# A change to a kernel

A Trainium2 kernel in Tile for eight cores. Each change is traced through the code before it is run; then its result is given, and at the end why.

## The inputs

From the reference program:

~~~python
kernel_name = 'mk_seq_postln_d1_jaxref_r4_a0f94d'
_drawn_inputs = setup_float32
def setup_float32(seed: int=0):
    np.random.seed(seed)
    _w = jnp.asarray
    def _L0_attn_setup():
        import math
        import jax, jax.numpy as jnp
        import numpy as np
        D = 256
        NH = 16
        DH = D // NH
        def _rope(q, k, base=10000.0):
            half = q.shape[-1] // 2
            freqs = jnp.arange(half, dtype=q.dtype) / half
            theta = 1.0 / base ** freqs
            t = jnp.arange(q.shape[-2], dtype=q.dtype)
            ang = t[:, None] * theta[None, :]
            cos = jnp.cos(ang)[None, None, :, :]
            sin = jnp.sin(ang)[None, None, :, :]
            def rot(x):
                x1, x2 = (x[..., :half], x[..., half:])
                return jnp.concatenate([x1 * cos - x2 * sin, x1 * sin + x2 * cos], axis=-1)
            return (rot(q), rot(k))
        key = jax.random.key(0)
        k1, k2, k3 = jax.random.split(key, 3)
        x = jax.random.normal(k1, (2, 512, D), dtype=jnp.float32)
        s = 1.0 / math.sqrt(D)
        W_qkv = jax.random.normal(k2, (D, 3 * D), dtype=jnp.float32) * s
        W_o = jax.random.normal(k3, (D, D), dtype=jnp.float32) * s
        return {'x': x, 'W_qkv': W_qkv, 'W_o': W_o}
    _L0_attn_in = _L0_attn_setup()
    def _L0_ffn_setup():
        import jax, jax.numpy as jnp
        import numpy as np
        IN_DIM = 256
        OUT_DIM = 256
        NUM_EXPERTS = 8
        TOP_K = 2
        key = jax.random.key(0)
        ks = jax.random.split(key, 5)
        s = 1.0 / np.sqrt(IN_DIM)
        x = jax.random.normal(ks[0], (4, 512, IN_DIM), dtype=jnp.float32)
        Wg = jax.random.uniform(ks[1], (IN_DIM, NUM_EXPERTS), jnp.float32, -s, s)
        bg = jnp.zeros((NUM_EXPERTS,), jnp.float32)
        We = jax.random.uniform(ks[2], (NUM_EXPERTS, OUT_DIM, IN_DIM), jnp.float32, -s, s)
        be = jax.random.uniform(ks[3], (NUM_EXPERTS, OUT_DIM), jnp.float32, -s, s)
        return {'x': x, 'Wg': Wg, 'bg': bg, 'We': We, 'be': be}
    _L0_ffn_in = _L0_ffn_setup()
    _d = {'L0_attn_x': _L0_attn_in['x'], 'L0_attn_W_qkv': _L0_attn_in['W_qkv'], 'L0_attn_W_o': _L0_attn_in['W_o'], 'L0_ffn_Wg': _L0_ffn_in['Wg'], 'L0_ffn_bg': _L0_ffn_in['bg'], 'L0_ffn_We': _L0_ffn_in['We'], 'L0_ffn_be': _L0_ffn_in['be']}
    _x0 = _d['L0_attn_x']
    _d['L0_attn_x'] = jax.random.normal(jax.random.fold_in(jax.random.key(0), 1), (16, 1024, 256), dtype=_x0.dtype)
    del _x0
    return _d
def setup_float32(seed=0):
    import zlib
    import numpy as np
    out = dict(_drawn_inputs(seed))
    spreads = {'L0_ffn_bg': (0.0, 0.1)}
    factors = {}
    for name, (base, spread) in spreads.items():
        noise = np.random.default_rng([zlib.crc32(name.encode()), seed]).standard_normal(out[name].shape)
        drawn = base * np.exp(spread * noise) if base else spread * noise
        out[name] = jnp.asarray(drawn.astype(out[name].dtype))
    for name, factor in factors.items():
        out[name] = (out[name] * factor).astype(out[name].dtype)
    return out
def setup_inputs():
    return {k: jnp.asarray(v).astype(jnp.bfloat16) for k, v in setup_float32(0).items()}
~~~

## The kernel

This version passes the check below.

~~~python
import numpy as np
import ml_dtypes
import concourse.bass as bass
import concourse.tile as tile
from concourse import mybir
from concourse.mybir import ActivationFunctionType as AF
from concourse.mybir import AluOpType as ALU
BF = mybir.dt.bfloat16
F32 = mybir.dt.float32
NB, T, D, NH, NE = 2, 1024, 256, 16, 8
NT = T // 128
ET = mybir.EngineType
ORDERED = {ET.PE, ET.DVE, ET.Activation, ET.Pool}
def input_shard_spec():
    return {"L0_attn_x": (("core_a", "core_b", "hbm"), None, None)}
def _const_table():
    p = np.arange(128)
    d = p % 16
    theta = 1.0 / (10000.0 ** ((d % 8) / 8.0))
    ang = np.arange(T)[None, :] * theta[:, None]
    cos = np.cos(ang)
    sin = np.where(d < 8, -1.0, 1.0)[:, None] * np.sin(ang)
    ident = np.eye(128)
    ix = np.zeros((128, 2, 136))
    ix[:, 0, 0:128] = ident
    ix[:, 1, 8:136] = ident
    small = np.concatenate([ident, ix.reshape(128, -1)], axis=1)
    even = ((p // 16) % 2 == 0).astype(np.float64)
    msk = np.stack([even, 1.0 - even], axis=1)
    return (
        np.concatenate([small, msk], axis=1).astype(ml_dtypes.bfloat16),
        np.concatenate([cos, sin], axis=1).astype(ml_dtypes.bfloat16),
    )
def kernel(tc, ins, outs):
    nc = tc.nc
    x_in, wqkv_in, wo_in = ins["L0_attn_x"], ins["L0_attn_W_qkv"], ins["L0_attn_W_o"]
    wg_in, bg_in, we_in, be_in = ins["L0_ffn_Wg"], ins["L0_ffn_bg"], ins["L0_ffn_We"], ins["L0_ffn_be"]
    out = outs[0]
    small_np, cs_np = _const_table()
    small_d = nc.inline_tensor(small_np, name="small_consts")
    cs_d = nc.inline_tensor(cs_np, name="rope_consts")
    PSUM = bass.MemoryType.PSUM
    with (
        tc.tile_pool(name="const", bufs=1) as cp,
        tc.tile_pool(name="work", bufs=5) as wp,
        tc.tile_pool(name="probs", bufs=32) as pp,
        tc.tile_pool(name="dram", bufs=1, space=bass.MemoryType.DRAM) as dp,
        tc.tile_pool(name="ps_s", bufs=3, space=PSUM) as ps_s,
        tc.tile_pool(name="ps_m", bufs=2, space=PSUM) as ps_m,
    ):
        wq = cp.tile([128, 2, 768], BF, name="wqkv")
        wsw = cp.tile([128, 2, 512], BF, name="wsw")
        sm = cp.tile([128, 128 + 272 + 2], BF, name="sm")
        cs = cp.tile([128, 2, T], BF, name="cs")
        wox = cp.tile([128, 2, 264], BF, name="wox")
        wo = cp.tile([128, 2, 256], BF, name="wo")
        wg = cp.tile([128, 2, NE], BF, name="wg")
        be = cp.tile([NE, D], BF, name="be")
        bgr = cp.tile([1, NE], BF, name="bgr")
        weT = cp.tile([128, 2, NE, D], BF, name="weT")
        xv = [x_in[b].rearrange("(t p) d -> p t d", p=128) for b in range(NB)]
        xs = {}
        for b, c in ((0, 0), (0, 1), (0, 2), (0, 3), (1, 0), (1, 1), (1, 2), (1, 3)):
            if c % 2 == 0:
                xt = pp.tile([128, 2, 2, D], BF, tag="p", name="x")
            xs[b, c] = xt[:, c % 2]
        we_nat = [pp.tile([128, 2, 2, D], BF, tag="p", name="we") for _ in range(4)]
        nc.sync.dma_start(out=xs[0, 0], in_=xv[0][:, 0:2, :])
        nc.scalar.dma_start(out=wq[:], in_=wqkv_in[:, :].rearrange("(k p) o -> p k o", p=128))
        nc.sync.dma_start(out=sm[:], in_=small_d[:, :])
        nc.scalar.dma_start(out=cs[:], in_=cs_d[:, :].rearrange("p (c t) -> p c t", c=2))
        for c in range(1, 4):
            nc.sync.dma_start(out=xs[0, c], in_=xv[0][:, 2 * c : 2 * c + 2, :])
        nc.sync.dma_start(out=wo[:], in_=wo_in[:, :].rearrange("(k p) o -> p k o", p=128))
        nc.sync.dma_start(out=wg[:], in_=wg_in[:, :].rearrange("(k p) e -> p k e", p=128))
        nc.sync.dma_start(out=be[:], in_=be_in[:, :])
        nc.sync.dma_start(out=bgr[:], in_=bg_in[:].unsqueeze(0))
        wev = we_in[:, :, :].rearrange("e (c p) i -> p e c i", p=128)
        for i in range(4):
            nc.sync.dma_start(out=we_nat[i][:], in_=wev[:, 2 * i : 2 * i + 2, :, :])
        for c in range(4):
            nc.sync.dma_start(out=xs[1, c], in_=xv[1][:, 2 * c : 2 * c + 2, :])
        ident = sm[:, 0:128]
        ix = sm[:, 128:400].rearrange("p (k o) -> p k o", k=2)
        mskb = sm[:, 400:402]
        msk = cp.tile([128, 2], F32, name="msk")
        neg1 = cp.tile([128, 128], BF, name="neg1")
        warm = cp.tile([128, 1], F32, name="warm")
        mhalf = cp.tile([128, 1], F32, name="mhalf")
        gs = cp.tile([128, 2, NE], F32, name="gs")
        nc.gpsimd.memset(neg1[:], -1.0)
        nc.gpsimd.memset(mhalf[:], -0.5)
        nc.vector.memset(warm[:], 0.0)
        nc.scalar.activation(warm[:], warm[:], AF.Exp)
        xT = [cp.tile([128, 2, T], BF, name=f"xT{b}") for b in range(NB)]
        qT = [cp.tile([128, 2, T], BF, name=f"qT{b}") for b in range(NB)]
        kM = [[cp.tile([128, 2, T], BF, name=f"k{m}{b}") for m in range(2)] for b in range(NB)]
        va = [cp.tile([128, NT, NH, 17], BF, name=f"va{b}") for b in range(NB)]
        for b in range(NB):
            nc.gpsimd.memset(va[b][:, :, :, 16:17], 1.0)
        rden = cp.tile([128, NB * NT, NH], F32, name="rden")
        obuf = cp.tile([128, NB * NT, D], BF, name="obuf")
        every = dp.tile([8, NB * NT, 128, D], BF, name="every")
        wv = wq[:, :, 0:512].rearrange("p k (h s d) -> p k h s d", s=2, d=8)
        sv = wsw[:].rearrange("p k (h s d) -> p k h s d", s=2, d=8)
        for k in range(2):
            nc.vector.tensor_copy(sv[:, k, :, 0, :], wv[:, k, :, 1, :])
            nc.vector.tensor_copy(sv[:, k, :, 1, :], wv[:, k, :, 0, :])
        nc.vector.tensor_copy(msk[:], mskb)
        def mtile(shape, dtype, name):
            return ps_m.tile(shape, dtype, tag="m", name=name)
        def rstd(dst, mv):
            nc.vector.tensor_scalar(out=dst[:], in0=mv[:, 1:2], scalar1=1e-5, scalar2=None, op0=ALU.add)
            nc.gpsimd.tensor_tensor(out=dst[:], in0=dst[:], in1=mhalf[:], op=ALU.pow)
        def qkv(b, c):
            early = b == 0 and c == 0
            eng = nc.vector if early else nc.gpsimd
            sl = slice(c * 256, (c + 1) * 256)
            yield 270, 330, 0
            tp = mtile([128, 2, 256], BF, "tp")
            for i in range(2):
                for k in range(2):
                    nc.tensor.transpose(tp[:, k, i * 128 : (i + 1) * 128], xs[b, c][:, i, k * 128 : (k + 1) * 128], ident)
            if early:
                nc.scalar.copy(xT[b][:, :, sl], tp[:])
            else:
                nc.vector.tensor_copy(xT[b][:, :, sl], tp[:])
            yield 530, 600, 1
            for g in range(2):
                for s in range(2):
                    ps = mtile([128, 2, 256], F32, "ab")
                    col = s * 256 + g * 128
                    for v, w in ((0, wq), (1, wsw)):
                        for k in range(2):
                            nc.tensor.matmul(ps[:, v, :], lhsT=w[:, k, col : col + 128], rhs=xT[b][:, k, sl], start=k == 0, stop=k == 1)
                    tt = wp.tile([128, 2, 256], BF, tag="rt", name="rt", bufs=3)
                    nc.vector.tensor_tensor(out=tt[:], in0=ps[:], in1=cs[:, :, sl], op=ALU.mult)
                    if s == 0:
                        eng.tensor_tensor(out=qT[b][:, g, sl], in0=tt[:, 0, :], in1=tt[:, 1, :], op=ALU.add)
                    else:
                        kr = wp.tile([128, 256], BF, tag="kr", name="kr", bufs=3)
                        eng.tensor_tensor(out=kr[:], in0=tt[:, 0, :], in1=tt[:, 1, :], op=ALU.add)
                        for m in range(2):
                            eng.tensor_scalar(out=kM[b][m][:, g, sl], in0=kr[:], scalar1=msk[:, m : m + 1], scalar2=None, op0=ALU.mult)
                    yield 530, 600, 0
            ps = mtile([128, 2, 256], F32, "vp")
            for i in range(2):
                t = 2 * c + i
                for k in range(2):
                    nc.tensor.matmul(ps[:, i, :], lhsT=xT[b][:, k, t * 128 : (t + 1) * 128], rhs=wq[:, k, 512:768], start=k == 0, stop=k == 1)
            nc.vector.tensor_copy(va[b][:, 2 * c : 2 * c + 2, :, 0:16], ps[:].rearrange("p i (h d) -> p i h d", d=16))
        def prep():
            for e in range(NE):
                yield 270, 330, 0
                tp = mtile([128, 2, 256], BF, "wt")
                for oc in range(2):
                    for k in range(2):
                        nc.tensor.transpose(tp[:, k, oc * 128 : (oc + 1) * 128], we_nat[e // 2][:, e % 2, oc, k * 128 : (k + 1) * 128], ident)
                nc.vector.tensor_copy(weT[:, :, e, :], tp[:])
        def prep_gate():
            yield 270, 700, 0
            woT = wp.tile([128, 2, 256], BF, name="woT", bufs=1)
            tp = mtile([128, 2, 256], BF, "wt")
            for oc in range(2):
                for k in range(2):
                    nc.tensor.transpose(tp[:, oc, k * 128 : (k + 1) * 128], wo[:, k, oc * 128 : (oc + 1) * 128], ident)
            nc.vector.tensor_copy(woT[:], tp[:])
            nc.vector.tensor_copy(wox[:, :, 0:128], wo[:, :, 0:128])
            nc.vector.tensor_copy(wox[:, :, 136:264], wo[:, :, 128:256])
            nc.vector.tensor_copy(ix[:, 0, 128:136], wg[:, 0, :])
            nc.vector.tensor_copy(ix[:, 1, 0:8], wg[:, 1, :])
            yield 110, 80, 1
            ps = mtile([128, 2, 2, NE], F32, "gp")
            for k in range(2):
                for oc in range(2):
                    nc.tensor.matmul(ps[:, 0, k, :], lhsT=woT[:, oc, k * 128 : (k + 1) * 128], rhs=wg[:, oc, :], start=oc == 0, stop=oc == 1)
            nc.vector.tensor_copy(wox[:, :, 128:136], ps[:, 0])
            yield 80, 80, 0
            ps = mtile([128, 2, NE], F32, "gp2")
            for k in range(2):
                nc.tensor.matmul(ps[:, 0, :], lhsT=neg1[:], rhs=wg[:, k, :], start=k == 0, stop=k == 1)
            nc.tensor.matmul(ps[:, 1, :], lhsT=neg1[0:1, :], rhs=bgr[0:1, :], start=True, stop=True)
            nc.vector.tensor_copy(gs[:], ps[:])
        def pv_work(b, t, P):
            yield 18 * (t + 1), 0, 0
            while longs[0]:
                yield 18 * (t + 1), 0, 1
            pv = mtile([128, NH, 17], F32, "pv")
            longs[0] += 1
            for hi, h in enumerate([0, 1, 2, 3, 8, 9, 10, 11, 4, 5, 6, 7, 12, 13, 14, 15]):
                g, j, par = h // 8, (h % 8) // 2, h % 2
                for kb in range(t + 1):
                    nc.tensor.matmul(pv[:, h, :], lhsT=P[kb][j // 2][:, j % 2, g * 2 + par, :], rhs=va[b][:, kb, h, :], start=kb == 0, stop=kb == t)
                if hi < NH - 1:
                    yield 18 * (t + 1), 0 if hi < NH - 2 else 630, 0
            bt = b * NT + t
            nc.vector.reciprocal(rden[:, bt, :], pv[:, :, 16])
            ybf = wp.tile([128, NH, 16], BF, name="ybf", bufs=8)
            nc.vector.tensor_tensor(out=ybf[:], in0=pv[:, :, 0:16], in1=rden[:, bt, :].unsqueeze(2).to_broadcast([128, NH, 16]), op=ALU.mult)
            longs[0] -= 1
            add(posts, post_work(b, t, ybf), 1)
        def post_work(b, t, ybf):
            bt = b * NT + t
            yield 140, 200, 0
            yf = ybf[:].rearrange("p h d -> p (h d)")
            tp = mtile([128, 2, 128], BF, "yt")
            for k in range(2):
                nc.tensor.transpose(tp[:, k, :], yf[:, k * 128 : (k + 1) * 128], ident)
            yT = wp.tile([128, 2, 128], BF, name="yT")
            nc.vector.tensor_copy(yT[:], tp[:])
            yield 420, 350, 1
            r = mtile([128, 264], F32, "r")
            tsl = slice(t * 128, (t + 1) * 128)
            for k in range(2):
                nc.tensor.matmul(r[:, k * 128 : k * 128 + 136], lhsT=xT[b][:, k, tsl], rhs=ix[:, k, :], start=k == 0, stop=False, skip_group_check=True)
            for k in range(2):
                nc.tensor.matmul(r[:], lhsT=yT[:, k, :], rhs=wox[:, k, :], start=False, stop=k == 1, skip_group_check=True)
            rb = wp.tile([128, 264], F32, name="rb")
            nc.vector.tensor_copy(rb[:], r[:])
            yield 0, 410, 0
            st = wp.tile([128, 2, 6], F32, name="st")
            mv = wp.tile([128, 2], F32, name="mv")
            rs = wp.tile([128, 1], F32, name="rs")
            nc.vector.bn_stats(st[:, 0, :], rb[:, 0:128])
            nc.vector.bn_stats(st[:, 1, :], rb[:, 136:264])
            yield 0, 100, 0
            nc.vector.bn_aggr(mv[:], st[:])
            yield 0, 100, 0
            rstd(rs, mv)
            x1 = wp.tile([128, 256], BF, name="x1")
            for k in range(2):
                nc.gpsimd.tensor_scalar(out=x1[:, k * 128 : (k + 1) * 128], in0=rb[:, k * 136 : k * 136 + 128], scalar1=mv[:, 0:1], scalar2=rs[:], op0=ALU.subtract, op1=ALU.mult)
            yield 0, 140, 0
            lg = wp.tile([128, NE], F32, name="lg")
            nc.vector.scalar_tensor_tensor(out=lg[:], in0=gs[:, 0, :], scalar=mv[:, 0:1], in1=rb[:, 128:136], op0=ALU.mult, op1=ALU.add)
            yield 0, 140, 1
            nc.vector.scalar_tensor_tensor(out=lg[:], in0=lg[:], scalar=rs[:], in1=gs[:, 1, :], op0=ALU.mult, op1=ALU.subtract)
            yield 0, 100, 0
            m8 = wp.tile([128, 8], F32, name="m8")
            nc.vector.max(m8[:], lg[:])
            yield 0, 100, 0
            nm = wp.tile([128, 1], F32, name="nm")
            nc.vector.tensor_scalar(out=nm[:], in0=m8[:, 0:1], scalar1=-1.0, scalar2=None, op0=ALU.mult)
            ge = wp.tile([128, NE], F32, name="ge")
            nc.scalar.activation(ge[:], lg[:], AF.Exp, bias=nm[:], scale=1.0)
            yield 0, 140, 1
            gsum = wp.tile([128, 1], F32, name="gsum")
            gw = wp.tile([128, NE], F32, name="gw")
            nc.vector.scalar_tensor_tensor(out=gw[:], in0=lg[:], scalar=m8[:, 1:2], in1=ge[:], op0=ALU.is_ge, op1=ALU.mult, accum_out=gsum[:])
            yield 0, 100, 0
            nc.vector.reciprocal(gsum[:], gsum[:])
            yield 0, 140, 0
            gb = wp.tile([128, NE], BF, name="gb")
            nc.vector.tensor_scalar(out=gb[:], in0=gw[:], scalar1=gsum[:], scalar2=None, op0=ALU.mult)
            yield 210, 330, 1
            x1p = mtile([128, 3, 128], BF, "x1p")
            for k in range(2):
                nc.tensor.transpose(x1p[:, k, :], x1[:, k * 128 : (k + 1) * 128], ident)
            nc.tensor.transpose(x1p[0:NE, 2, :], gb[:], ident)
            gT = wp.tile([NE, 128], BF, name="gT")
            nc.vector.tensor_copy(gT[:], x1p[0:NE, 2, :])
            x1T = wp.tile([128, 2, 128], BF, name="x1T")
            nc.vector.tensor_copy(x1T[:], x1p[:, 0:2, :])
            gd = dp.tile([NE, 128], BF, name=f"gd{bt}", tag=f"gd{bt}")
            nc.sync.dma_start(out=gd[:], in_=gT[:])
            G = wp.tile([128, NE, 128], BF, name="G")
            nc.sync.dma_start(out=G[:], in_=gd[:].unsqueeze(0).to_broadcast([128, NE, 128]))
            yield 0, 335, 4
            xg = wp.tile([128, NE, 2, 128], BF, name="xg", bufs=4)
            def scale(i):
                nc.vector.tensor_tensor(
                    out=xg[:, 2 * i : 2 * i + 2],
                    in0=x1T[:].unsqueeze(1).to_broadcast([128, 2, 2, 128]),
                    in1=G[:, 2 * i : 2 * i + 2, :].unsqueeze(2).to_broadcast([128, 2, 2, 128]),
                    op=ALU.mult,
                )
            scale(0)
            yield 0, 335, 0
            scale(1)
            yield 560, 335, 1
            finish_gen(prep_box[0])
            while longs[0]:
                yield 560, 335, 1
            yp = mtile([128, 256], F32, "yp")
            longs[0] += 1
            nc.tensor.matmul(yp[:], lhsT=gT[:], rhs=be[:], start=True, stop=False, skip_group_check=True)
            for k in range(2):
                nc.tensor.matmul(yp[:, k * 128 : (k + 1) * 128], lhsT=x1T[:, k, :], rhs=ident, start=False, stop=False, skip_group_check=True)
            for e in range(NE):
                for k in range(2):
                    nc.tensor.matmul(yp[:], lhsT=xg[:, e, k, :], rhs=weT[:, k, e, :], start=False, stop=e == NE - 1 and k == 1, skip_group_check=True)
                if e % 2 == 1 and e < NE - 1:
                    if e < 5:
                        scale(e // 2 + 2)
                    yield 530, 335, 0
            ac = wp.tile([128, 256], F32, name="ac")
            nc.vector.tensor_copy(ac[:], yp[:])
            longs[0] -= 1
            yield 0, 335, 0
            st2 = wp.tile([128, 6], F32, name="st2")
            mv2 = wp.tile([128, 2], F32, name="mv2")
            rs2 = wp.tile([128, 1], F32, name="rs2")
            nc.vector.bn_stats(st2[:], ac[:])
            yield 0, 100, 0
            nc.vector.bn_aggr(mv2[:], st2[:])
            yield 0, 100, 0
            rstd(rs2, mv2)
            nc.gpsimd.tensor_scalar(out=obuf[:, bt, :], in0=ac[:], scalar1=mv2[:, 0:1], scalar2=rs2[:], op0=ALU.subtract, op1=ALU.mult)
            done_tile(bt)
        groups = [(0, 2), (2, 4), (4, 6), (6, 8), (8, 10), (10, 12), (12, 14), (14, 15), (15, 16)]
        cc_box = []
        prep_box = []
        stores = []
        ov = out[:, :, :].rearrange("(r b) (t p) d -> r (b t) p d", b=NB, p=128)
        def flush_stores():
            while stores:
                lo, hi = stores.pop(0)
                nc.sync.dma_start(out=ov[:, lo:hi], in_=every[:, lo:hi])
        def done_tile(bt):
            for i, (lo, hi) in enumerate(groups):
                if hi - 1 == bt:
                    cc = cc_box[0]
                    inc = cc.remote_dma_broadcast_einops(every[:, lo:hi], obuf[:, lo:hi, :], remote_sem=cc.sems[i], repeat="R p t f -> S R t p f")
                    cc.wait_inc(cc.sems[i], inc, acquire=[every[:, lo:hi]])
                    flush_stores()
                    stores.append((lo, hi))
        units = [(b, t, kb) for b in range(NB) for t in range(NT) for kb in [t] + list(range(t))]
        unit = [0]
        pvq = []
        selects = []
        posts = []
        chores = []
        longs = [0]
        tok = [0, 0]
        def add(queue, gen, away=0):
            pe, dve, _ = next(gen)
            queue.append([gen, unit[0] + away, pe, dve])
        def advance(ent, queue):
            tok[0] -= ent[2]
            tok[1] -= ent[3]
            try:
                pe, dve, away = next(ent[0])
            except StopIteration:
                queue.remove(ent)
                return
            ent[2:] = [pe, dve]
            if away > 0:
                ent[1] = unit[0] + away
        def ready(ent):
            return ent[1] <= unit[0] and (tok[0] > 0 or ent[2] == 0) and (tok[1] > 0 or ent[3] == 0)
        def step(pe, dve):
            tok[0] = min(tok[0], 0) + pe
            tok[1] = min(tok[1], 0) + dve
            first = True
            moved = True
            pvn = 0
            while moved:
                moved = False
                for _ in range(4):
                    if pvq and pvn < 1000 and ready(pvq[0]):
                        pvn += pvq[0][2]
                        advance(pvq[0], pvq)
                        moved = True
                if first:
                    moved |= chore()
                    first = False
                for ent in posts[:4]:
                    if ready(ent):
                        advance(ent, posts)
                        moved = True
                if not moved:
                    moved = chore()
        def chore():
            for ent in chores[:2]:
                if ready(ent):
                    advance(ent, chores)
                    return True
            return False
        def finish_gen(gen):
            for _ in gen:
                pass
        with tc.collective(replica_groups=[list(range(8))], shared_outs=[every[:]], sems=len(groups)) as cc, tc.manual_schedule(engines=ORDERED):
            cc_box.append(cc)
            chunks = {(b, c): qkv(b, c) for b in range(NB) for c in range(4)}
            finish_gen(chunks[(0, 0)])
            gate = prep_gate()
            prep_box.append(prep())
            for gen in [gate, chunks[(0, 1)], chunks[(0, 2)], chunks[(0, 3)], prep_box[0], chunks[(1, 0)], chunks[(1, 1)], chunks[(1, 2)], chunks[(1, 3)]]:
                add(chores, gen)
            Ps = {}
            for u, (b, t, kb) in enumerate(units):
                unit[0] = u
                if u == 2:
                    finish_gen(gate)
                if kb == t and t % 2 == 0:
                    finish_gen(chunks[(b, t // 2)])
                st = [ps_s.tile([128, 2, 4, 128], F32, tag="s", name="s") for _ in range(2)]
                for gi in range(4):
                    g, par = gi // 2, gi % 2
                    for j in range(4):
                        rows = slice(32 * j, 32 * j + 32)
                        nc.tensor.matmul(
                            st[j // 2][:, j % 2, gi, :],
                            lhsT=kM[b][par][rows, g, kb * 128 : (kb + 1) * 128],
                            rhs=qT[b][rows, g, t * 128 : (t + 1) * 128],
                            start=True,
                            stop=True,
                        )
                P = []
                for p in range(2):
                    pt = pp.tile([128, 2, 4, 128], BF, tag="p", name="p")
                    nc.scalar.activation(pt[:], st[p][:], AF.Exp, scale=0.25)
                    if kb == t:
                        selects.append(pt)
                    P.append(pt)
                Ps.setdefault((b, t), {})[kb] = P
                if (kb == t - 1) or t == 0:
                    add(pvq, pv_work(b, t, Ps.pop((b, t))), 2 if t else 3)
                step(1300, 1750)
                for _ in range(2 if t < 2 else 1):
                    if selects:
                        pt = selects.pop(0)
                        nc.gpsimd.affine_select(out=pt[:], in_=pt[:], pattern=[[0, 8], [1, 128]], compare_op=ALU.is_ge, fill=0.0, base=0, channel_multiplier=-1)
            while posts or pvq or chores:
                unit[0] += 1
                step(1300, 1750)
            flush_stores()
~~~

## The check

Each version is built for the chip and then run in the instruction-level simulator with its race detector on. The run must end, and the outputs must be finite and agree with the reference within bounds. A version can fail by a data race, a semaphore race, a deadlock, NaN or inf, wrong values, a read of memory that it has not written, or a refusal by the build. The simulator fills memory that was never written with NaN and refuses most reads of bytes that still belong to an earlier tile. Tile gives a tile its slot at its first write; tiles of one tag take their slots in the order in which the code first writes them, while other ready work may be reordered; a deadlock over slots is found when the kernel is built.

## Change 1, to the kernel above

~~~diff
--- before.py
+++ after.py
@@ -21,10 +21,7 @@
     cos = np.cos(ang)
     sin = np.where(d < 8, -1.0, 1.0)[:, None] * np.sin(ang)
     ident = np.eye(128)
-    ix = np.zeros((128, 2, 136))
-    ix[:, 0, 0:128] = ident
-    ix[:, 1, 8:136] = ident
-    small = np.concatenate([ident, ix.reshape(128, -1)], axis=1)
+    small = ident
     even = ((p // 16) % 2 == 0).astype(np.float64)
     msk = np.stack([even, 1.0 - even], axis=1)
     return (
@@ -50,10 +47,10 @@
     ):
         wq = cp.tile([128, 2, 768], BF, name="wqkv")
         wsw = cp.tile([128, 2, 512], BF, name="wsw")
-        sm = cp.tile([128, 128 + 272 + 2], BF, name="sm")
+        sm = cp.tile([128, 128 + 2], BF, name="sm")
         cs = cp.tile([128, 2, T], BF, name="cs")
         wox = cp.tile([128, 2, 264], BF, name="wox")
-        wo = cp.tile([128, 2, 256], BF, name="wo")
+        wo = wox[:, :, 0:256]
         wg = cp.tile([128, 2, NE], BF, name="wg")
         be = cp.tile([NE, D], BF, name="be")
         bgr = cp.tile([1, NE], BF, name="bgr")
@@ -71,7 +68,7 @@
         nc.scalar.dma_start(out=cs[:], in_=cs_d[:, :].rearrange("p (c t) -> p c t", c=2))
         for c in range(1, 4):
             nc.sync.dma_start(out=xs[0, c], in_=xv[0][:, 2 * c : 2 * c + 2, :])
-        nc.sync.dma_start(out=wo[:], in_=wo_in[:, :].rearrange("(k p) o -> p k o", p=128))
+        nc.sync.dma_start(out=wo, in_=wo_in[:, :].rearrange("(k p) o -> p k o", p=128))
         nc.sync.dma_start(out=wg[:], in_=wg_in[:, :].rearrange("(k p) e -> p k e", p=128))
         nc.sync.dma_start(out=be[:], in_=be_in[:, :])
         nc.sync.dma_start(out=bgr[:], in_=bg_in[:].unsqueeze(0))
@@ -81,8 +78,7 @@
         for c in range(4):
             nc.sync.dma_start(out=xs[1, c], in_=xv[1][:, 2 * c : 2 * c + 2, :])
         ident = sm[:, 0:128]
-        ix = sm[:, 128:400].rearrange("p (k o) -> p k o", k=2)
-        mskb = sm[:, 400:402]
+        mskb = sm[:, 128:130]
         msk = cp.tile([128, 2], F32, name="msk")
         neg1 = cp.tile([128, 128], BF, name="neg1")
         warm = cp.tile([128, 1], F32, name="warm")
@@ -126,22 +122,39 @@
             else:
                 nc.vector.tensor_copy(xT[b][:, :, sl], tp[:])
             yield 530, 600, 1
-            for g in range(2):
+            kr = wp.tile([128, 2, 256], BF, tag="kr", name="kr", bufs=2)
+            if c < 2 and b == 0:
+                for s in range(2):
+                    for g in range(2):
+                        ps = mtile([128, 2, 256], F32, "ab")
+                        col = s * 256 + g * 128
+                        for v, w in ((0, wq), (1, wsw)):
+                            for k in range(2):
+                                nc.tensor.matmul(ps[:, v, :], lhsT=w[:, k, col : col + 128], rhs=xT[b][:, k, sl], start=k == 0, stop=k == 1)
+                        tt = wp.tile([128, 2, 256], BF, tag="rt", name="rt", bufs=3)
+                        nc.vector.tensor_tensor(out=tt[:], in0=ps[:], in1=cs[:, :, sl], op=ALU.mult)
+                        dst = kr[:, g, :] if s else qT[b][:, g, sl]
+                        eng.tensor_tensor(out=dst, in0=tt[:, 0, :], in1=tt[:, 1, :], op=ALU.add)
+                        yield 530, 600, 0
+            else:
+                raws = []
                 for s in range(2):
                     ps = mtile([128, 2, 256], F32, "ab")
-                    col = s * 256 + g * 128
-                    for v, w in ((0, wq), (1, wsw)):
+                    for g in range(2):
+                        col = s * 256 + g * 128
                         for k in range(2):
-                            nc.tensor.matmul(ps[:, v, :], lhsT=w[:, k, col : col + 128], rhs=xT[b][:, k, sl], start=k == 0, stop=k == 1)
-                    tt = wp.tile([128, 2, 256], BF, tag="rt", name="rt", bufs=3)
-                    nc.vector.tensor_tensor(out=tt[:], in0=ps[:], in1=cs[:, :, sl], op=ALU.mult)
-                    if s == 0:
-                        eng.tensor_tensor(out=qT[b][:, g, sl], in0=tt[:, 0, :], in1=tt[:, 1, :], op=ALU.add)
-                    else:
-                        kr = wp.tile([128, 256], BF, tag="kr", name="kr", bufs=3)
-                        eng.tensor_tensor(out=kr[:], in0=tt[:, 0, :], in1=tt[:, 1, :], op=ALU.add)
-                        for m in range(2):
-                            eng.tensor_scalar(out=kM[b][m][:, g, sl], in0=kr[:], scalar1=msk[:, m : m + 1], scalar2=None, op0=ALU.mult)
+                            nc.tensor.matmul(ps[:, g, :], lhsT=wq[:, k, col : col + 128], rhs=xT[b][:, k, sl], start=k == 0, stop=k == 1)
+                    raw = wp.tile([128, 2, 256], BF, tag="raw", name="raw", bufs=4)
+                    nc.vector.tensor_copy(raw[:], ps[:])
+                    swd = dp.tile([128, 512], BF, name=f"swd{b}{c}{s}", tag=f"swd{b}{c}{s}")
+                    swp = wp.tile([128, 2, 256], BF, tag="swp", name="swp", bufs=4)
+                    nc.sync.dma_start(out=swd[:], in_=raw[:].rearrange("p g t -> p (g t)"))
+                    for hs in range(2):
+                        nc.sync.dma_start(
+                            out=swp[:].rearrange("(h s d) g t -> h s d (g t)", s=2, d=8)[:, hs],
+                            in_=swd[:].rearrange("(h s d) f -> h s d f", s=2, d=8)[:, 1 - hs],
+                        )
+                    raws.append((raw, swp))
                     yield 530, 600, 0
             ps = mtile([128, 2, 256], F32, "vp")
             for i in range(2):
@@ -149,6 +162,22 @@
                 for k in range(2):
                     nc.tensor.matmul(ps[:, i, :], lhsT=xT[b][:, k, t * 128 : (t + 1) * 128], rhs=wq[:, k, 512:768], start=k == 0, stop=k == 1)
             nc.vector.tensor_copy(va[b][:, 2 * c : 2 * c + 2, :, 0:16], ps[:].rearrange("p i (h d) -> p i h d", d=16))
+            yield 0, 260, 0
+            if not (c < 2 and b == 0):
+                yield 0, 330, 3
+                tts = []
+                for s, (raw, swp) in enumerate(raws):
+                    tt = wp.tile([128, 2, 2, 256], BF, tag="rt2", name="rt2", bufs=2)
+                    for v, src in ((0, raw), (1, swp)):
+                        nc.vector.tensor_tensor(out=tt[:, v], in0=src[:], in1=cs[:, v : v + 1, sl].to_broadcast([128, 2, 256]), op=ALU.mult)
+                        if v == 0:
+                            yield 0, 330, 0
+                    eng.tensor_tensor(out=kr[:] if s else qT[b][:, :, sl], in0=tt[:, 0], in1=tt[:, 1], op=ALU.add)
+                    yield 0, 330 if s == 0 else 260, s
+            for m in range(2):
+                nc.vector.tensor_scalar(out=kM[b][m][:, :, sl], in0=kr[:], scalar1=msk[:, m : m + 1], scalar2=None, op0=ALU.mult)
+                if m == 0:
+                    yield 0, 260, 0
         def prep():
             for e in range(NE):
                 yield 270, 330, 0
@@ -165,16 +194,12 @@
                 for k in range(2):
                     nc.tensor.transpose(tp[:, oc, k * 128 : (k + 1) * 128], wo[:, k, oc * 128 : (oc + 1) * 128], ident)
             nc.vector.tensor_copy(woT[:], tp[:])
-            nc.vector.tensor_copy(wox[:, :, 0:128], wo[:, :, 0:128])
-            nc.vector.tensor_copy(wox[:, :, 136:264], wo[:, :, 128:256])
-            nc.vector.tensor_copy(ix[:, 0, 128:136], wg[:, 0, :])
-            nc.vector.tensor_copy(ix[:, 1, 0:8], wg[:, 1, :])
             yield 110, 80, 1
             ps = mtile([128, 2, 2, NE], F32, "gp")
             for k in range(2):
                 for oc in range(2):
                     nc.tensor.matmul(ps[:, 0, k, :], lhsT=woT[:, oc, k * 128 : (k + 1) * 128], rhs=wg[:, oc, :], start=oc == 0, stop=oc == 1)
-            nc.vector.tensor_copy(wox[:, :, 128:136], ps[:, 0])
+            nc.vector.tensor_copy(wox[:, :, 256:264], ps[:, 0])
             yield 80, 80, 0
             ps = mtile([128, 2, NE], F32, "gp2")
             for k in range(2):
@@ -212,29 +237,28 @@
             r = mtile([128, 264], F32, "r")
             tsl = slice(t * 128, (t + 1) * 128)
             for k in range(2):
-                nc.tensor.matmul(r[:, k * 128 : k * 128 + 136], lhsT=xT[b][:, k, tsl], rhs=ix[:, k, :], start=k == 0, stop=False, skip_group_check=True)
+                nc.tensor.matmul(r[:, k * 128 : k * 128 + 128], lhsT=xT[b][:, k, tsl], rhs=ident, start=k == 0, stop=False, skip_group_check=True)
+                nc.tensor.matmul(r[:, 256:264], lhsT=xT[b][:, k, tsl], rhs=wg[:, k, :], start=False, stop=False, skip_group_check=True)
             for k in range(2):
                 nc.tensor.matmul(r[:], lhsT=yT[:, k, :], rhs=wox[:, k, :], start=False, stop=k == 1, skip_group_check=True)
             rb = wp.tile([128, 264], F32, name="rb")
             nc.vector.tensor_copy(rb[:], r[:])
-            yield 0, 410, 0
-            st = wp.tile([128, 2, 6], F32, name="st")
+            yield 0, 335, 0
+            st = wp.tile([128, 6], F32, name="st")
             mv = wp.tile([128, 2], F32, name="mv")
             rs = wp.tile([128, 1], F32, name="rs")
-            nc.vector.bn_stats(st[:, 0, :], rb[:, 0:128])
-            nc.vector.bn_stats(st[:, 1, :], rb[:, 136:264])
+            nc.vector.bn_stats(st[:], rb[:, 0:256])
             yield 0, 100, 0
             nc.vector.bn_aggr(mv[:], st[:])
             yield 0, 100, 0
             rstd(rs, mv)
-            x1 = wp.tile([128, 256], BF, name="x1")
-            for k in range(2):
-                nc.gpsimd.tensor_scalar(out=x1[:, k * 128 : (k + 1) * 128], in0=rb[:, k * 136 : k * 136 + 128], scalar1=mv[:, 0:1], scalar2=rs[:], op0=ALU.subtract, op1=ALU.mult)
             yield 0, 140, 0
             lg = wp.tile([128, NE], F32, name="lg")
-            nc.vector.scalar_tensor_tensor(out=lg[:], in0=gs[:, 0, :], scalar=mv[:, 0:1], in1=rb[:, 128:136], op0=ALU.mult, op1=ALU.add)
-            yield 0, 140, 1
+            nc.vector.scalar_tensor_tensor(out=lg[:], in0=gs[:, 0, :], scalar=mv[:, 0:1], in1=rb[:, 256:264], op0=ALU.mult, op1=ALU.add)
+            yield 0, 460, 1
+            x1 = wp.tile([128, 256], BF, name="x1")
             nc.vector.scalar_tensor_tensor(out=lg[:], in0=lg[:], scalar=rs[:], in1=gs[:, 1, :], op0=ALU.mult, op1=ALU.subtract)
+            nc.vector.tensor_scalar(out=x1[:], in0=rb[:, 0:256], scalar1=mv[:, 0:1], scalar2=rs[:], op0=ALU.subtract, op1=ALU.mult)
             yield 0, 100, 0
             m8 = wp.tile([128, 8], F32, name="m8")
             nc.vector.max(m8[:], lg[:])
~~~

### Trace

1. Hunks in order.
 - `small = ident`; `sm` shrinks to [128, 130]; the mask moves to columns 128:130.
 - `wo` becomes `wox[:, :, 0:256]`, and the DMA writes into it.
 - `qkv`: `kr` becomes [128, 2, 256] with two slots. Chunks (0,0) and (0,1) keep the `wsw` path. The other six project once, copy to `raw`, go through a DRAM tile `swd` into `swp`, then combine with `rt2`. `kM` moves to VectorE at the end.
 - `prep_gate`: the `wox`/`ix` copies go, and the gate product goes to columns 256:264.
 - `post_work`: `r` is laid out as 0:256 plus 256:264, with one `bn_stats`; `x1` moves to VectorE.

2. Constants. `np.concatenate([small, msk], axis=1)` is 128 + 2 = 130 columns, which equals `sm`. The name `ix` has no reader left: its only uses in `prep_gate` and in the `r` matmuls are removed. `mskb` reads 128:130, inside the DMA.

3. `wox` ownership. Columns 0:256 are written by `dma_start(out=wo, ...)` and columns 256:264 by `tensor_copy(wox[:, :, 256:264], ps[:, 0])`, both [128, 2, 8]. Together that is all 264 columns. `finish_gen(gate)` at u == 2 is the latest point at which the copy is issued. The first `pv_work` is added with away 3, so the first post's `r` comes after it in code order. Tile orders the DMA before the transposes and matmuls that read it.

4. PSUM bits in `r` (264 × 4 = 1056 bytes, one bank). The issue order is:
 - k=0 to 0:128 with `start=True`, which clears the bank's bits;
 - k=0 to 256:264 without start: bits clear, so overwrite;
 - k=1 to 128:256: bits clear, so overwrite;
 - k=1 to 256:264: bits set, so add;
 - two full-width matmuls that add.
 Does anything stale survive? The Trainium skill's PSUM page says the start clears the whole 2 KiB bank over the written quadrants, so all 264 columns begin afresh. The value is x + y·Wo, and x·wg + y·Wo·wg in the tail.

5. Post chain. `bn_stats(st[:], rb[:, 0:256])` has the same form as the existing `bn_stats(st2[:], ac[:])`. `lg` reads 256:264. `x1` is now written after `rstd`, reading fp32 `rb`, `mv` and `rs`, before the transposes of `x1`. The Pool write of `rs` to the VectorE read is tracked. Nothing is read early.

6. Early chunks. s=0 writes `qT` for g=0,1 and s=1 writes `kr[:, g, :]` for g=0,1, so both halves are complete before `kM`. For (0,0), `finish_gen` runs before unit 0; (0,1) is finished by t=2 at the latest, before the scores read `kM` columns 256:512. Neither leaves `kM` unwritten.

7. Late chunks, arithmetic. `ps[:, g, :]` takes two 256-column groups of 1 KiB in one bank. Group g=0 closes before g=1 starts, so its cleared bits cost nothing. `raw` holds the projection. `wsw` exchanged the 8-wide halves of each 16, and `swp` half hs receives `swd` half 1 - hs, the same exchange. `cs[:, v : v + 1, sl].to_broadcast([128, 2, 256])` applies one table to both g, which fits because the angle depends on p % 16 only. The added bf16 rounding is one step per product.

8. The `swp` DMA. The destination is `swp[:].rearrange("(h s d) g t -> h s d (g t)", ...)[:, hs]`, shape [8, 8, 512]: dim 0 steps 16 partitions, dim 1 steps one. Is that addressed as meant? The skill's DMA page warns that an SBUF-side pattern whose later dim steps whole partitions builds and runs, yet on trn2 lands inside dim 0's partition row. Taken literally, partitions 1 to 7 of each run would stay unwritten and 512-element runs would be written past the tile. The page exempts a destination walked through a shape register; the printed line does not show which form is lowered. Read flat, 8 × 8 partitions for each hs cover all 128 exactly once. This stays open; if the simulator takes dim 0 alone, the outcome is a read of unwritten bytes.

9. Ordering of the round trip. The `raw` copy, the write of `swd`, two reads into `swp`, then `tensor_tensor` on `swp`: each goes through a Tile tile, so Tile supplies completion waits. Each `swd{b}{c}{s}` has its own tag and is never reused. The sync queue's own order is not relied on.

10. Slots. `chores[:2]` allows two chunks in progress; forced finishing takes the oldest unfinished one.
 - `raw` and `swp`: two per chunk, four live, `bufs=4`.
 - `kr`: one per chunk, `bufs=2`.
 - `rt2`: the s=0 tile is consumed by the add before s=1 is written, so one per chunk, `bufs=2`.
 A third chunk starts only after an entry leaves the list, so its slot's last reader is already issued. `ab` tiles are read in the same segment, so the two PSUM slots are not held across a yield beyond the one counted by `longs`.

11. Probability slots. Late chunks now take more yields, so `x` of b=1 may be kept longer. At t=7, rows 6 and 7 need 14 + 16 = 30 slots and two `x` tiles remain, which makes 32. Row 6's `pv_work` (16 advances, about 126 of PE budget each) is expected to end within the eight units of row 7, so the peak stays below that. No cycle is seen; the exact token schedule was not run.

12. Space, per partition, 32-byte rounding.
 - const: 3072 + 2048 + 288 + 4096 + 1056 + 32 + 512 + 32 + 8192 + 256 + about 160 + 8192 + 8192 + 16384 + 8704 + 1024 + 8192 = about 70,430.
 - probs: 32 × 2048 = 65,536.
 - work: rt 3072, kr 2048, raw 4096, swp 4096, rt2 4096, woT 1024, ybf 4096, yT 2560, rb 5280, x1 2560, gT 1280, x1T 2560, G 10240, xg 16384, ac 5120, and thirteen small tags at 160 each, 2080: 70,592.
 The total is about 206,560 against roughly 208 KiB = 212,992. It fits with some 6 KiB to spare.

13. Weighing. Layout, bits, slots and space close. The riskiest access is the `swp` destination with two partition dims; it closes only if the DMA is taken flat, when the two `hs` transfers fill all 128 partitions. If it is not, a read of unwritten memory would come first, ahead of wrong values. A pass is the likelier forecast, with that doubt kept.

Verdict before the run: it passes the check (chance of passing: 64 in 100).

### Result

The version read memory that it had not written, or went out of bounds.

~~~text
concourse.bass_interp.WorkerFailure: Worker process crashed during simulation: 1 (exit code 1), 2 (exit code 1), 3 (exit code 1), 4 (exit code 1), 5 (exit code 1), 6 (exit code 1), 7 (exit code 1), 8 (exit code 1)
Worker 1 raised ValueError: swp_458: access pattern [[8192, 8], [1, 4096]] at element offset 0, with 2-byte elements, spans bytes [0, 8192) of each partition, counted from the tensor's first byte there, but the tensor's bytes there are [0, 1024). On trn2 a run past the end does not wrap into the next partition: it lands on whatever is allocated after the tensor in the same one. Keep the access inside the tensor, or allocate one tensor that covers the whole range
(The other workers' errors are in this exception's `raised`, and on stderr.)
~~~

## Trying a fix

Step 8 found it. In swp_458, [[8192, 8], [1, 4096]] is its 16-partition step in elements and eight 512-element rows merged into one run: 8192 bytes against the tile's 1024. The exchange must happen in DRAM, leaving SBUF one partition dim.

~~~diff
--- before.py
+++ after.py
@@ -148,11 +148,13 @@
                     nc.vector.tensor_copy(raw[:], ps[:])
                     swd = dp.tile([128, 512], BF, name=f"swd{b}{c}{s}", tag=f"swd{b}{c}{s}")
+                    swe = dp.tile([128, 512], BF, name=f"swe{b}{c}{s}", tag=f"swe{b}{c}{s}")
                     swp = wp.tile([128, 2, 256], BF, tag="swp", name="swp", bufs=4)
                     nc.sync.dma_start(out=swd[:], in_=raw[:].rearrange("p g t -> p (g t)"))
                     for hs in range(2):
                         nc.sync.dma_start(
-                            out=swp[:].rearrange("(h s d) g t -> h s d (g t)", s=2, d=8)[:, hs],
+                            out=swe[:].rearrange("(h s d) f -> h s d f", s=2, d=8)[:, hs],
                             in_=swd[:].rearrange("(h s d) f -> h s d f", s=2, d=8)[:, 1 - hs],
                         )
+                    nc.sync.dma_start(out=swp[:].rearrange("p g t -> p (g t)"), in_=swe[:])
                     raws.append((raw, swp))
                     yield 530, 600, 0
~~~

Both exchange transfers now touch only DRAM, where a run of 4096 elements is legal, and together fill all 128 rows of swe. One plain 128-partition load then fills swp. Tile orders the chain through swd, swe and swp. The new DRAM tiles have their own tags and take no SBUF. The kernel already copies DRAM to DRAM in flush_stores. What remains is a later numeric or ordering fault that the crash hid. Chance of passing: 87 in 100.

The patched version passed the check.

The run confirms that the access pattern was the fault and that the exchange through `swe` gives values within bounds; the patched version was not run on a chip. The patch cures the fault and keeps the change. Each exchange takes four transfers and a second DRAM tile, where three transfers stood. "The exchange must happen in DRAM" is too strong: sixteen transfers, each of eight consecutive partitions from `swd` into `swp`, would also have a single partition dim.

## Why change 1 failed

The deciding rule is in the Trainium skill's DMA page and in the message: dim 0 alone picks partitions, and later dims run inside dim 0's partition row. A DRAM tile has no partitions, so the same view is legal there.

Before the change no DMA had to exchange rows between partitions: `wsw` held the exchanged halves as weight columns, copied along the free dim, and the matmul put them on the right rows.

The fault would matter on a chip too: that page measured such a DMA landing in unrelated SBUF bytes. This kernel on a chip is not run.

The trace in hindsight. Step 8 reached the fault and then left it undecided: "the printed line does not show which form is lowered". The exemption it leaned on is for a destination walked through a shape register. The printed call is a plain `nc.sync.dma_start` whose slices are Python integers, and nothing in it asks for a register, so the warning applied directly. Step 13 then kept "A pass is the likelier forecast", although `swp` was filled as meant only on the flat reading that the page denies.

Step 8 also predicted a read of unwritten bytes; the checker stopped earlier, at the out-of-bounds pattern itself, though the result line names both as one kind of failure. Step 7's "the same exchange" holds for the failing version only under that flat reading; in the patched version DRAM supplies it. The sums of step 12 recount correctly, to 206,560.

To carry over. When a change adds a DMA whose SBUF side is rearranged, write out its dims: only dim 0 may step partitions, and the later dims together must stay within one partition's bytes of the tile. A documented exemption counts only when the printed call shows the form it requires.
